# A change to a kernel

A Trainium2 kernel in Tile for eight cores. Each change is traced through the code before it is run; then its result is given, and at the end why.

## The inputs

From the reference program:

~~~python
kernel_name = 'mk_flamingo_gated_d1_seqx_r4_a6f72b'
~~~

The reference program's inputs, by name, type and shape, before any split over the cores:

~~~text
x: bfloat16 [4, 512, 512]
ctx_512: bfloat16 [4, 512, 128]
g_xattn: bfloat16 [1]
g_ffn: bfloat16 [1]
L0_xattn_W_k: bfloat16 [128, 128]
L0_xattn_b_k: bfloat16 [128]
L0_xattn_ln_gamma: bfloat16 [512]
L0_xattn_ln_beta: bfloat16 [512]
L0_ffn_gate_weight: bfloat16 [8, 512]
L0_ffn_w_gate: bfloat16 [8, 352, 512]
L0_ffn_w_up: bfloat16 [8, 352, 512]
L0_ffn_w_down: bfloat16 [8, 512, 352]
L0_ffn_sw_gate: bfloat16 [704, 512]
L0_ffn_sw_up: bfloat16 [704, 512]
L0_ffn_sw_down: bfloat16 [512, 704]
~~~

## The kernel

This version passes the check below.

~~~python
from concourse import bass, mybir
from concourse.libnrt import (
    PhysicalAddress,
    get_dma_mask_from_physical,
    logical_to_physical_core_id,
)
F32 = mybir.dt.float32
BF = mybir.dt.bfloat16
I32 = mybir.dt.int32
ALU = mybir.AluOpType
ACTF = mybir.ActivationFunctionType
AX = mybir.AxisListType
C8 = ("core_a", "core_b", "hbm")
E, CAP = 8, 128
ROUND = 128
FT = (128, 128, 96)
S512 = 512 ** -0.5
def input_shard_spec():
    return {
        "x": (("core_a", "core_b"), "hbm", None),
        "ctx_512": (("core_a", "core_b"), None, None),
        "L0_ffn_w_gate": (C8, None, None),
        "L0_ffn_w_up": (C8, None, None),
        "L0_ffn_w_down": (C8, None, None),
        "L0_ffn_sw_gate": ("hbm", ("core_a", "core_b")),
        "L0_ffn_sw_up": ("hbm", ("core_a", "core_b")),
        "L0_ffn_sw_down": (("core_a", "core_b"), "hbm"),
    }
def flat(ap):
    n = len(ap.shape) - 1
    names = " ".join("abcd"[:n])
    return ap.rearrange(f"p {names} -> p ({names})") if n > 1 else ap
def flat8(ap):
    n = len(ap.shape) - 2
    names = " ".join("abcd"[:n])
    return ap.rearrange(f"p r {names} -> p r ({names})") if n > 1 else ap
def kernel(tc, ins, outs):
    with tc.sbuf_pool(name="sb", bufs=1) as sb, tc.psum_pool(name="pm", bufs=1) as pmm, tc.manual_schedule():
        body(tc, ins, outs[0], sb, pmm)
def body(tc, ins, out, sb, pmm):
    nc = tc.nc
    V, S, G, PE, SP = nc.vector, nc.scalar, nc.gpsimd, nc.tensor, nc.sync
    def tile(shape, dt, name):
        return sb.tile(shape, dt, name=name)
    mm = [pmm.tile([128, 512], F32, name=f"mm{i}") for i in range(5)]
    tw = pmm.tile([128, 512], F32, name="tw")
    acc = [pmm.tile([128, 512], F32, name=f"acc{i}") for i in range(2)]
    turn = [0]
    def bank():
        turn[0] += 1
        return mm[turn[0] % 5]
    def bf(t):
        return t[:].bitcast(BF)
    x_sb = tile([128, 2, 512], BF, "x_sb")
    ctx_sb = tile([128, 4, 128], BF, "ctx_sb")
    w_sb = tile([128, 128], BF, "w_sb")
    gb = tile([1, 2, 512], BF, "gb")
    gx = tile([128, 2], BF, "gx")
    gw_sb = tile([8, 512], BF, "gw_sb")
    sg_sb = tile([88, 4, 128], BF, "sg_sb")
    su_sb = tile([88, 4, 128], BF, "su_sb")
    sd_sb = tile([128, 352], BF, "sd_sb")
    wg_sb = tile([128, 3, 512], BF, "wg_sb")
    wu_sb = tile([128, 3, 512], BF, "wu_sb")
    wd_sb = tile([128, 4, 352], BF, "wd_sb")
    SP.dma_start(out=ctx_sb[:], in_=ins["ctx_512"][0].rearrange("(p m) c -> p m c", m=4))
    SP.dma_start(out=x_sb[:], in_=ins["x"][0].rearrange("(i p) h -> p i h", p=128))
    SP.dma_start(out=sg_sb[:], in_=ins["L0_ffn_sw_gate"].rearrange("(p m) h -> p m h", m=4))
    SP.dma_start(out=su_sb[:], in_=ins["L0_ffn_sw_up"].rearrange("(p m) h -> p m h", m=4))
    SP.dma_start(out=gb[:, 0, :], in_=ins["L0_xattn_ln_gamma"][:].unsqueeze(0))
    SP.dma_start(out=gb[:, 1, :], in_=ins["L0_xattn_ln_beta"][:].unsqueeze(0))
    SP.dma_start(out=sd_sb[:], in_=ins["L0_ffn_sw_down"][:, :])
    for m in range(3):
        for dst, nm in ((wg_sb, "L0_ffn_w_gate"), (wu_sb, "L0_ffn_w_up")):
            SP.dma_start(out=dst[0:FT[m], m, :], in_=ins[nm][0, 128 * m:128 * m + FT[m], :])
    SP.dma_start(out=wd_sb[:], in_=ins["L0_ffn_w_down"][0].rearrange("(c p) f -> p c f", p=128))
    ident = tile([128, 128], BF, "ident")
    onesm = tile([128, 128], BF, "onesm")
    ones1 = tile([128, 128], BF, "ones1")
    neg1 = tile([1, 128], BF, "neg1")
    nhalf = tile([128, 1], F32, "nhalf")
    warm = tile([128, 1], F32, "warm")
    nonem = tile([128, 1], BF, "nonem")
    utri = tile([128, 128], BF, "utri")
    iota = tile([128, 512], F32, "iota")
    iotab = tile([128, CAP], BF, "iotab")
    iotah = tile([128, 512], mybir.dt.float16, "iotah")
    gT = tile([128, 3, E * CAP], BF, "gT")
    yT = tile([128, 4, 512 + CAP], BF, "yT")
    xs = tile([128, 4, E * CAP], BF, "xs")
    mS = tile([128, 2, 352], BF, "mS")
    mSD = tile([128, 384], BF, "mSD")
    sb_su = tile([128, 3, 256], BF, "su")
    mG = [tile([128, 4, 2, fm], BF, f"mG{m}") for m, fm in enumerate(FT)]
    mD = [tile([128, 384], BF, f"mD{h}") for h in range(4)]
    aS = tile([128, 8, 2, 352], BF, "aS")
    aSD = tile([128, 8, 3, 128], BF, "aSD")
    aGt = [tile([128, 64 * fm + 128 - fm], BF, f"aG{m}") for m, fm in enumerate(FT)]
    aG = [t[:, 0:64 * fm].rearrange("p (r f) -> p r f", r=8) for t, fm in zip(aGt, FT)]
    aD = [tile([128, 8, 3, 128], BF, f"aD{h}") for h in range(4)]
    o_sb = tile([128, 4, 256], BF, "o_sb")
    o_all = tile([128, 4, 8, 256], BF, "o_all")
    V.memset(ident[:], 0.0)
    V.memset(nhalf[:], -0.5)
    V.memset(onesm[:], 1.0 / 512)
    V.memset(nonem[:], -1.0 / 512)
    V.memset(ones1[:], 1.0)
    V.memset(neg1[:], -1.0)
    V.memset(acc[0][96:128, 128:192], 0.0)
    V.memset(aGt[2][:, 64 * 96:], 0.0)
    for n in (3, 4, 1):
        V.memset(mm[n][:], 0.0)
    S.activation(warm[:], nhalf[:], ACTF.Exp)
    for n in (2, 0):
        S.activation(mm[n][:], nhalf[:, 0:1].to_broadcast([128, 512]), ACTF.Copy, scale=0.0)
    G.affine_select(out=ident[:], in_=ident[:], compare_op=ALU.not_equal, fill=1.0, base=0,
                    pattern=[[-1, 128]], channel_multiplier=1)
    G.dma_start(out=w_sb[:], in_=ins["L0_xattn_W_k"][:, :])
    G.dma_start(out=gx[:, 0:1], in_=ins["g_xattn"][:].unsqueeze(0).to_broadcast([128, 1]))
    G.dma_start(out=gx[:, 1:2], in_=ins["g_ffn"][:].unsqueeze(0).to_broadcast([128, 1]))
    G.dma_start(out=gw_sb[:], in_=ins["L0_ffn_gate_weight"][:, :])
    pieces = [(flat(mS[:]), flat8(aS[:]))] + [(flat(mG[m][:]), aG[m]) for m in range(3)] + \
        [(mD[h][:], flat8(aD[h][:])) for h in range(2)] + [(mSD[:], flat8(aSD[:]))] + \
        [(mD[h][:], flat8(aD[h][:])) for h in range(2, 4)]
    with tc.collective(replica_groups=[list(range(8))], shared_outs=[a for _, a in pieces] + [o_all[:]],
                       sems=len(pieces) + 6) as cc:
        def gather(n):
            m_, a_ = pieces[n]
            inc = cc.remote_dma_broadcast_einops(a_, m_, remote_sem=cc.sems[n], repeat="R p f -> S p R f")
            cc.wait_inc(cc.sems[n], inc, acquire=[a_])
        for _ in range(17):
            PE.matmul(acc[1][:, 0:128], onesm[:], ones1[:], start=True, stop=True)
        xT = tile([128, 4, 256], BF, "xT")
        p_x = [bf(bank()), bf(bank())]
        xv = x_sb[:].rearrange("p i (q m) -> p i m q", m=4)
        def x_T(u):
            for m in range(2):
                for i in range(2):
                    PE.transpose(p_x[u][:, m * 256 + i * 128:m * 256 + i * 128 + 128], xv[:, i, 2 * u + m, :], ident[:])
            S.copy(xT[:, 2 * u:2 * u + 2, :].rearrange("p a b -> p (a b)"), p_x[u][:, 0:512])
        p_mean = bank()
        for m in range(4):
            PE.matmul(p_mean[:, 128:129], ctx_sb[:, m, :], nonem[:], start=(m == 0), stop=(m == 3))
        for m in range(4):
            PE.matmul(p_mean[:, 0:128], onesm[:], ctx_sb[:, m, :], start=(m == 0), stop=(m == 3))
        cmean = tile([128, 129], F32, "cmean")
        V.tensor_copy(cmean[:], p_mean[:, 0:129])
        p_c = bf(bank())
        for m in range(4):
            PE.transpose(p_c[:, m * 128:(m + 1) * 128], ctx_sb[:, m, :], ident[:])
        ctxcT = tile([128, 512], BF, "ctxcT")
        S.activation(ctxcT[:].rearrange("c (p m) -> c m p", m=4), p_c[:, 0:512].rearrange("c (m p) -> c m p", m=4),
                     ACTF.Identity, bias=cmean[:, 128:129])
        ctxc = tile([128, 4, 128], BF, "ctxc")
        V.tensor_tensor(ctxc[:], ctx_sb[:], cmean[:, 0:128].unsqueeze(1).to_broadcast([128, 4, 128]), ALU.subtract)
        x_T(0)
        p_a = bank()
        PE.matmul(p_a[:, 0:128], w_sb[:], w_sb[:], start=True, stop=True)
        a_sb = tile([128, 128], BF, "a_sb")
        V.tensor_copy(a_sb[:], p_a[:, 0:128])
        st = [tile([128, 6], F32, f"st{i}") for i in range(2)]
        mv = [tile([128, 2], F32, f"mv{i}") for i in range(2)]
        epsb = [tile([128, 1], F32, f"epsb{i}") for i in range(2)]
        m2 = [tile([128, 1], F32, f"m2{i}") for i in range(2)]
        nb = [tile([128, 1], F32, f"nb{i}") for i in range(2)]
        V.bn_stats(st[0][:], x_sb[:, 0, :])
        x_T(1)
        p_u, p_ac = mm[0], acc[0]
        PE.matmul(p_ac[:], a_sb[:], ctxcT[:], start=True, stop=True)
        acT = tile([128, 512], BF, "acT")
        V.tensor_copy(acT[:], p_ac[:])
        p = bf(tw)
        for q, t in enumerate((sg_sb, su_sb)):
            for m in range(4):
                o = q * 352 + m * 88
                PE.transpose(p[:, o:o + 88], t[:, m, :], ident[0:88, 0:88])
        S.copy(mS[:].rearrange("c q (p m) -> c q m p", m=4), p[:, 0:704].rearrange("c (q m p) -> c q m p", q=2, m=4))
        gather(0)
        for m in range(4):
            PE.matmul(p_u[:, 0:256], ctxc[:, m, :], xT[:, m, :], start=(m == 0), stop=(m == 3))
        ngam, nbet = tile([128, 512], BF, "ngam"), mm[2]
        for q, t in enumerate((mm[1], nbet)):
            PE.matmul(t[:], neg1[:], gb[:, q, :], start=True, stop=True)
        uT = tile([128, 256], BF, "uT")
        S.copy(uT[:], p_u[:, 0:256])
        tg = tile([128, 2], F32, "tg")
        S.activation(tg[:], gx[:], ACTF.Tanh)
        tgx, tgf = tg[:, 0:1], tg[:, 1:2]
        V.bn_stats(st[1][:], x_sb[:, 1, :])
        for i in range(2):
            V.bn_aggr(mv[i][:], st[i][:])
        for i in range(2):
            V.tensor_scalar(epsb[i][:], mv[i][:, 1:2], 1e-5, 512e-6, ALU.add, ALU.mult)
        for i in range(2):
            V.scalar_tensor_tensor(m2[i][:], tgx, 1.0 / 512, mv[i][:, 0:1], ALU.mult, ALU.add)
        for i in range(2):
            V.tensor_scalar(nb[i][:], m2[i][:], -S512, None, ALU.mult)
        def gate_up_T(m, t):
            fm = FT[m]
            p = bf(t)
            for k in range(4):
                for q, w in enumerate((wg_sb, wu_sb)):
                    o = (k * 2 + q) * fm
                    PE.transpose(p[:, o:o + fm], w[0:fm, m, k * 128:(k + 1) * 128], ident[0:fm, 0:fm])
            return flat(mG[m][:]), p[:, 0:8 * fm]
        def down_T(src, dst, t, o):
            p = bf(t)
            for m, fm in enumerate(FT):
                PE.transpose(p[0:fm, o + m * 128:o + (m + 1) * 128], src[:, 128 * m:128 * m + fm], ident[:])
            return dst[:], p[:, o:o + 384]
        p_s = [mm[3], mm[4]]
        p_w = mm[0]
        turn[0] = 0
        def spin(n, t=p_w):
            for _ in range(n):
                PE.matmul(t[:], a_sb[:], acT[:], start=True, stop=True)
        for i in range(2):
            PE.matmul(p_s[i][:], uT[:, i * 128:(i + 1) * 128], acT[:], start=True, stop=True)
        dG = [gate_up_T(m, (acc[1], tw, acc[0])[m]) for m in range(3)]
        r, ssq = [], []
        for i in range(2):
            q_ = tile([128, 1], F32, f"ssq{i}")
            S.activation(xs[:, i, 0:512], p_s[i][:], ACTF.Square, scale=S512, accum_out=q_[:])
            ssq.append(q_)
            if i == 0:
                S.copy(ngam[:], mm[1][:])
        S.copy(*dG[0])
        for i in range(2):
            v = tile([128, 1], F32, f"v{i}")
            V.tensor_scalar(v[:], ssq[i][:], epsb[i][:], None, ALU.add)
            r_ = tile([128, 1], F32, f"r{i}")
            G.tensor_tensor(r_[:], v[:], nhalf[:], ALU.pow)
            r.append(r_)
        gather(1)
        G.affine_select(out=utri[:], in_=ones1[:], compare_op=ALU.is_gt, fill=0.0, base=0,
                        pattern=[[1, 128]], channel_multiplier=-1)
        G.iota(iota[:], pattern=[[1, 512]], base=0, channel_multiplier=0, allow_small_or_imprecise_dtypes=True)
        G.tensor_scalar_add(iotab[:], iota[:, 0:CAP], 1.0)
        G.tensor_copy(iotah[:], iota[:])
        zt = [tile([128, 512], F32, f"zt{i}") for i in range(2)]
        ex = [tile([128, 512], F32, f"ex{i}") for i in range(2)]
        x2 = tile([128, 2, 512], F32, "x2")
        xhi = tile([128, 2, 512], BF, "xhi")
        xlo = tile([128, 2, 512], BF, "xlo")
        xhT = tile([128, 4, 256], BF, "xhT")
        xlT = tile([128, 4, 256], BF, "xlT")
        nmx = [tile([128, 1], F32, f"mx{i}") for i in range(2)]
        sm = [tile([128, 1], F32, f"sm{i}") for i in range(2)]
        rs = [tile([128, 1], F32, f"rs{i}") for i in range(2)]
        var = [tile([128, 1], F32, f"var{i}") for i in range(2)]
        vv = [tile([128, 1], F32, f"vv{i}") for i in range(2)]
        r2 = [tile([128, 1], F32, f"r2{i}") for i in range(2)]
        nm = [tile([128, 1], F32, f"nm{i}") for i in range(2)]
        def logit(i):
            V.scalar_tensor_tensor(zt[i][:], p_s[i][:], r[i][:], ngam[:], ALU.mult, ALU.mult)
        def top(i):
            V.tensor_tensor_reduce(zt[i][:], zt[i][:], nbet[:], 1.0, 3.0e38, ALU.add, ALU.min, nmx[i][:])
            S.activation(ex[i][:], zt[i][:], ACTF.Exp, scale=-1.0, bias=nmx[i][:], accum_out=sm[i][:])
        def ratio(i):
            V.reciprocal(rs[i][:], sm[i][:])
            V.tensor_mul(rs[i][:], rs[i][:], tgx)
        def residual(i):
            V.scalar_tensor_tensor(x2[:, i, :], ex[i][:], rs[i][:], x_sb[:, i, :], ALU.mult, ALU.add)
        def square(i):
            S.activation(xs[:, 2 + i, 0:512], x2[:, i, :], ACTF.Square, scale=S512, bias=nb[i][:], accum_out=var[i][:])
        def rstd(i):
            V.tensor_scalar_add(vv[i][:], var[i][:], 1e-5)
            G.tensor_tensor(r2[i][:], vv[i][:], nhalf[:], ALU.pow)
        def norm(i):
            V.tensor_scalar(xhi[:, i, :], x2[:, i, :], m2[i][:], r2[i][:], ALU.subtract, ALU.mult)
        def norm32(i):
            S.activation(ex[i][:], x2[:, i, :], ACTF.Identity, scale=r2[i][:], bias=nm[i][:])
        def shift(i):
            V.scalar_tensor_tensor(nm[i][:], m2[i][:], -1.0, r2[i][:], ALU.mult, ALU.mult)
        p_h = [bf(bank()), bf(bank())]
        def xhi_T(i):
            for k in range(4):
                PE.transpose(p_h[i][:, k * 128:(k + 1) * 128], xhi[:, i, k * 128:(k + 1) * 128], ident[:])
        def xh_evac(i):
            (S.copy, V.tensor_copy)[i](xhT[:, :, i * 128:(i + 1) * 128],
                                       p_h[i][:, 0:512].rearrange("p (k t) -> p k t", k=4))
        logit(0)
        dD = [down_T(wd_sb[:, h, :], mD[h], acc[1], 384 * h) for h in range(2)]
        top(0)
        S.copy(*dG[1])
        S.copy(*dD[0])
        gather(2)
        logit(1)
        spin(10)
        dD += [down_T(wd_sb[:, 2 + h, :], mD[2 + h], tw, 384 * h) for h in range(2)]
        gwT = tile([128, 4, 8], BF, "gwT")
        p_g = bf(tw)[:, 1024 - 32:1024]
        for k in range(4):
            PE.transpose(p_g[:, k * 8:(k + 1) * 8], gw_sb[:, k * 128:(k + 1) * 128], ident[0:8, 0:8])
        spin(6)
        ratio(0)
        residual(0)
        square(0)
        top(1)
        rstd(0)
        S.copy(*dG[2])
        gather(3)
        S.copy(*dD[1])
        shift(0)
        norm(0)
        xhi_T(0)
        xh_evac(0)
        ratio(1)
        residual(1)
        square(1)
        spin(2)
        rstd(1)
        norm32(0)
        shift(1)
        norm(1)
        norm32(1)
        S.activation(warm[:], var[1][:], ACTF.Silu)
        G.memset(gT[96:128, 2, :], 0.0)
        for h in range(4):
            G.memset(yT[:, h, :], 0.0)
        gs = tile([128, 6, 256], BF, "gs")
        aSDv = aSD[:].rearrange("p (c s) t h -> p s t c h", s=2)
        sl = [tile([128, 512], BF, f"sl{i}") for i in range(4)]
        nsl = [0]
        su = sb_su
        def silu(pg, rows):
            nsl[0] = (nsl[0] + 1) % 4
            o = sl[nsl[0]][0:rows, 0:pg.shape[1]]
            S.activation(o, pg[0:rows, :], ACTF.Silu)
            return o
        def shared(ft, i):
            n = FT[ft]
            b = bank()
            for q in range(2):
                for half in range(2):
                    o = q * 256 + half * 128
                    for k in range(4):
                        PE.matmul(b[0:n, o:o + 128], aS[:, 2 * k + half, q, ft * 128:ft * 128 + n],
                                  xhT[:, k, i * 128:(i + 1) * 128], start=(k == 0), stop=(k == 3))
            s_ = silu(b[:, 0:256], n)
            o = gs[0:n, 2 * ft:2 * ft + 2, i * 128:(i + 1) * 128]
            u = b[0:n, 256:512]
            eng = V
            if i == 1:
                S.copy(su[0:n, ft, :], u)
                u, eng = su[0:n, ft, :], G
            return lambda: eng.tensor_tensor(o, s_.rearrange("p (a b) -> p a b", a=2),
                                             u.rearrange("p (a b) -> p a b", a=2), ALU.mult)
        mul00 = shared(0, 0)
        V.tensor_tensor(xlo[:, 0, :], ex[0][:], xhi[:, 0, :], ALU.subtract)
        mul10 = shared(1, 0)
        xhi_T(1)
        xh_evac(1)
        V.tensor_tensor(xlo[:, 1, :], ex[1][:], xhi[:, 1, :], ALU.subtract)
        V.tensor_copy(flat(gwT[:]), p_g)
        dSD = down_T(sd_sb, mSD, acc[0], 0)
        mul20 = shared(2, 0)
        gather(4)
        gather(5)
        p_l = bf(bank())
        for i in range(2):
            for k in range(4):
                PE.transpose(p_l[:, i * 512 + k * 128:i * 512 + (k + 1) * 128], xlo[:, i, k * 128:(k + 1) * 128], ident[:])
        V.tensor_copy(xlT[:].rearrange("p k (i t) -> p i k t", i=2), p_l.rearrange("p (i k t) -> p i k t", i=2, k=4))
        mul00()
        mul10()
        mul01 = shared(0, 1)
        mul20()
        for i in range(2):
            for n, src in enumerate((xhT, xlT)):
                for k in range(4):
                    PE.matmul(acc[1][:, i * 8:i * 8 + 8], src[:, k, i * 128:(i + 1) * 128], gwT[:, k, :],
                              start=(n == 0 and k == 0), stop=(n == 1 and k == 3))
        S.copy(*dSD)
        S.copy(*dD[2])
        S.copy(*dD[3])
        lg = tile([128, 2, 8], F32, "lg")
        V.tensor_copy(flat(lg[:]), acc[1][:, 0:16])
        m8 = tile([128, 2, 8], F32, "m8")
        i8 = tile([128, 2, 8], mybir.dt.uint32, "i8")
        for i in range(2):
            V.max(out=m8[:, i, :], in_=lg[:, i, :])
        for i in range(2):
            V.max_index(out=i8[:, i, :], in_max=m8[:, i, :], in_values=lg[:, i, :])
        els = tile([128, 2, 2, 2, 8], F32, "els")
        es = els[:, 0]
        iota8 = iota[:, 0:8].unsqueeze(1).unsqueeze(1).to_broadcast([128, 2, 2, 8])
        pick = i8[:, :, 0:2].rearrange("p i s -> p s i").unsqueeze(3).to_broadcast([128, 2, 2, 8])
        for q, op in enumerate((ALU.is_equal, ALU.is_gt)):
            V.tensor_tensor(els[:, q], iota8, pick, op)
        mx2 = tile([128, 2, 2, 8], BF, "mx2")
        V.tensor_tensor(mx2[:].rearrange("p i q e -> p q i e"), els[:, :, 0], els[:, :, 1], ALU.add)
        dd = tile([128, 2, 8], F32, "dd")
        V.tensor_tensor(dd[:], m8[:], m8[:, :, 0:1].to_broadcast([128, 2, 8]), ALU.subtract)
        th = tile([128, 2, 8], F32, "th")
        S.activation(flat(th[:]), flat(dd[:]), ACTF.Tanh, scale=0.5)
        mul01()
        mul11 = shared(1, 1)
        p_pos = acc[1][:, 64:96]
        PE.matmul(p_pos[:, 0:8], utri[:], mx2[:, 0, 0, :], start=True, stop=True)
        PE.matmul(p_pos[:, 8:16], ones1[:], mx2[:, 0, 0, :], start=True, stop=False)
        PE.matmul(p_pos[:, 8:16], utri[:], mx2[:, 1, 0, :], start=False, stop=True)
        for i in range(2):
            PE.matmul(p_pos[:, 16:32], ones1[:], mx2[:, i].rearrange("p a b -> p (a b)"),
                      start=(i == 0), stop=(i == 1))
        mul21 = shared(2, 1)
        P = tile([128, 2, 8, CAP], BF, "P")
        pc = p_pos[:, 0:16].rearrange("p (i e) -> p i e", i=2)
        pmb = tile([128, 2, 8], BF, "pmb")
        V.scalar_tensor_tensor(pmb[:], pc, 1.0, mx2[:, :, 0, :], ALU.add, ALU.mult)
        pmf = tile([128, 8], F32, "pmf")
        V.scalar_tensor_tensor(pmf[:], pc[:, 1, :], 1.0, mx2[:, 1, 0, :], ALU.add, ALU.mult)
        tab = tile([1, 24], I32, "tab")
        V.tensor_scalar(tab[:, 0:8], p_pos[0:1, 16:24], 1.0, float(ROUND), ALU.max, ALU.min)
        for i, hf in ((0, 0), (1, 0), (0, 1)):
            V.tensor_tensor(P[:, i, 4 * hf:4 * hf + 4], iotab[:].unsqueeze(1).to_broadcast([128, 4, CAP]),
                            pmb[:, i, 4 * hf:4 * hf + 4].unsqueeze(2).to_broadcast([128, 4, CAP]), ALU.is_equal)
        for e in range(4, 8):
            G.tensor_scalar(P[:, 1, e, :], iotab[:], pmf[:, e:e + 1], None, ALU.is_equal)
        V.tensor_copy(tab[:, 8:16], p_pos[0:1, 24:32])
        pos = tile([128, 32], F32, "pos")
        V.tensor_copy(pos[:], p_pos)
        over = tile([1, 1], F32, "over")
        V.tensor_reduce(over[:], p_pos[0:1, 16:24], AX.X, ALU.max)
        V.tensor_scalar(tab[:, 16:17], over[:], float(ROUND), None, ALU.is_gt)
        pv = pos[:, 0:16].rearrange("p (i e) -> p i e", i=2)
        el = tile([128, 2, 8], F32, "el")
        hm = tile([128, 2, 8], F32, "hm")
        V.tensor_scalar(hm[:], th[:], -1.0, 1.0, ALU.mult, ALU.add)
        V.tensor_scalar_add(el[:], th[:], 1.0)
        V.reciprocal(hm[:], hm[:])
        gather(6)
        mul11()
        mul21()
        _, cnts = nc.values_load_multi_w_load_instructions(
            tab[0:1, 0:8], engines=[mybir.EngineType.PE], min_val=1, max_val=ROUND,
            skip_runtime_bounds_check_because="the table is clamped to this range where it is written")
        srs = [PE.shape_register(e) for e in range(8)]
        for e0, e1 in ((0, 3), (3, 6), (6, 8)):
            PE.move_shape(srs[e0:e1], [[(1, cnts[e])] for e in range(e0, e1)])
        for hf in range(2):
            for k in range(4):
                p_d = bank()
                for ee in range(4):
                    e = 4 * hf + ee
                    for i in range(2):
                        PE.matmul(p_d[:, ee * CAP:(ee + 1) * CAP].shape_from_register(srs[e]),
                                  xhi[:, i, k * 128:(k + 1) * 128], P[:, i, e, :].shape_from_register(srs[e]),
                                  start=(i == 0), stop=(i == 1), skip_group_check=True)
                (S.copy, V.tensor_copy)[k % 2](xs[:, k, hf * 512:(hf + 1) * 512], p_d[:])
        def gate_up(m, hf, by_pool=False):
            fm = FT[m]
            pg, pu = bank(), bank()
            for q, dst in enumerate((pg, pu)):
                for ee in range(4):
                    e = 4 * hf + ee
                    for k in range(4):
                        w0 = ((e * 4 + k) * 2 + q) * fm
                        PE.matmul(dst[:, ee * CAP:(ee + 1) * CAP].shape_from_register(srs[e]),
                                  aGt[m][:, w0:w0 + 128],
                                  xs[:, k, e * CAP:(e + 1) * CAP].shape_from_register(srs[e]),
                                  start=(k == 0), stop=(k == 3), skip_group_check=True)
            s_ = silu(pg, fm)
            o = gT[0:fm, m, hf * 512:(hf + 1) * 512]
            if by_pool:
                u = sb_su[0:fm, 0:2, :].rearrange("p a b -> p (a b)")
                S.copy(u, pu[0:fm, :])
                G.tensor_tensor(o, s_[0:fm, :], u, ALU.mult)
            else:
                V.tensor_tensor(o, s_[0:fm, :], pu[0:fm, :], ALU.mult)
        Wm = tile([128, 2, 512], BF, "Wm")
        wab = [zt[i // 2][:].bitcast(BF)[:, 512 * (i % 2):512 * (i % 2) + 512] for i in range(4)]
        def weigh(i):
            for s in range(2):
                V.tensor_scalar(wab[2 * i + s], iotah[:], gp[:, s, i:i + 1], wm[:, s, i:i + 1],
                                        ALU.is_equal, ALU.mult)
            G.tensor_add(Wm[:, i, :], wab[2 * i], wab[2 * i + 1])
        pm2 = tile([128, 2, 8], BF, "pm2")
        wt = tile([128, 2, 2, 8], F32, "wt")
        def second_round(ba, bb):
            bas = xlT[:, :, 0:128]
            gas = xlT[:, 0:3, 128:256]
            P2 = P[:, :, 0, :]
            V.tensor_scalar_add(pm2[:], pmb[:], -float(ROUND))
            V.tensor_tensor(wt[:].rearrange("p s i e -> p (s i) e"), es[:].rearrange("p s i e -> p (s i) e"),
                            wv[:].rearrange("p s i -> p (s i)").unsqueeze(2).to_broadcast([128, 4, 8]), ALU.mult)
            V.tensor_tensor(wt[:, 0], wt[:, 0], wt[:, 1], ALU.add)
            with tc.For_i(0, 8, 1) as e:
                V.tensor_tensor(P2, iotab[:].unsqueeze(1).to_broadcast([128, 2, CAP]),
                                pm2[:, :, bass.ds(e, 1)].to_broadcast([128, 2, CAP]), ALU.is_equal)
                for k in range(4):
                    for i in range(2):
                        PE.matmul(ba[:, k * CAP:(k + 1) * CAP], xhi[:, i, k * 128:(k + 1) * 128], P2[:, i, :],
                                  start=(i == 0), stop=(i == 1), skip_group_check=True)
                V.tensor_copy(bas, ba[:].rearrange("p (k n) -> p k n", k=4))
                for m, fm in enumerate(FT):
                    for q, t in enumerate((ba, bb)):
                        for k in range(4):
                            PE.matmul(t[0:fm, m * CAP:(m + 1) * CAP],
                                      aGt[m][:, bass.ds(e * (8 * fm) + (k * 2 + q) * fm, fm)], bas[:, k, :],
                                      start=(k == 0), stop=(k == 3), skip_group_check=True)
                for r, c0, c1 in ((128, 0, 2), (96, 2, 3)):
                    S.activation(sl[0][0:r, c0 * CAP:c1 * CAP], ba[0:r, c0 * CAP:c1 * CAP], ACTF.Silu)
                    V.tensor_tensor(gas[0:r, c0:c1, :],
                                    sl[0][0:r, c0 * CAP:c1 * CAP].rearrange("p (m n) -> p m n", n=CAP),
                                    bb[0:r, c0 * CAP:c1 * CAP].rearrange("p (m n) -> p m n", n=CAP), ALU.mult)
                for h in range(4):
                    for m, fm in enumerate(FT):
                        PE.matmul(ba[:, h * 128:(h + 1) * 128], gas[0:fm, m, :],
                                  aD[h][0:fm, bass.ds(e, 1), m, :], start=(m == 0), stop=(m == 2),
                                  skip_group_check=True)
                V.tensor_copy(xlo[:, 0, :], ba[:])
                V.tensor_tensor(P2, P2, wt[:, 0, :, bass.ds(e, 1)].to_broadcast([128, 2, CAP]), ALU.mult)
                for i in range(2):
                    PE.transpose(bf(bb)[:, i * 128:(i + 1) * 128], P2[:, i, :], ident[:])
                V.tensor_copy(xlo[:, 1, 0:256], bf(bb)[:, 0:256])
                for i, t in enumerate((ba, bb)):
                    PE.matmul(t[:], xlo[:, 1, i * 128:(i + 1) * 128], xlo[:, 0, :], start=True, stop=True)
                    V.scalar_tensor_tensor(x2[:, i, :], t[:], tgf, x2[:, i, :], ALU.mult, ALU.add)
        y = tile([128, 4, 512], BF, "y")
        WT = tile([128, 4, 256], BF, "WT")
        def down(h, hf):
            p_y = bank()
            for ee in range(4):
                e = 4 * hf + ee
                for m in range(3):
                    PE.matmul(p_y[:, ee * CAP:(ee + 1) * CAP].shape_from_register(srs[e]),
                              aD[h][:, e, m, :],
                              gT[:, m, e * CAP:(e + 1) * CAP].shape_from_register(srs[e]),
                              start=(m == 0), stop=(m == 2), skip_group_check=True)
            return p_y
        def pack(h, hf, p_y, ees=range(4)):
            for ee in ees:
                e = 4 * hf + ee
                (V.tensor_copy, S.copy)[h % 2](yT[:, h, bass.ds(offs[h % 2][e], CAP)],
                                               p_y[:, ee * CAP:(ee + 1) * CAP])
        def unpack(h):
            p = bf(bank() if h % 2 else tw)[:, 0:512]
            for s in range(4):
                PE.transpose(p[:, s * 128:(s + 1) * 128], yT[:, h, s * 128:(s + 1) * 128], ident[:])
            (V.tensor_copy, S.copy)[h % 2](y[:, :, h * 128:(h + 1) * 128], p.rearrange("p (s t) -> p s t", s=4))
        def combine(c):
            for i in range(2):
                for s in range(4):
                    PE.matmul(acc[i][:, c * 256:(c + 1) * 256], WT[:, s, i * 128:(i + 1) * 128],
                              y[:, s, c * 256:(c + 1) * 256], start=False, stop=(s == 3), skip_group_check=True)
        def finish(c):
            for i in range(2):
                V.scalar_tensor_tensor(o_sb[:, 2 * c + i, :], acc[i][:, c * 256:(c + 1) * 256], tgf,
                                       x2[:, i, c * 256:(c + 1) * 256], ALU.mult, ALU.add)
        def shared_down(c):
            for i in range(2):
                for t in range(6):
                    n = FT[t // 2]
                    PE.matmul(acc[i][:, c * 256:(c + 1) * 256], gs[0:n, t, i * 128:(i + 1) * 128],
                              aSDv[0:n, t % 2, t // 2, 2 * c:2 * c + 2], start=(t == 0), stop=False,
                              skip_group_check=True)
        gather(7)
        z8 = tile([128, 2], F32, "z8")
        den = tile([128, 2], F32, "den")
        wv = tile([128, 2, 2], F32, "wv")
        t1 = tile([128, 2, 2, 8], F32, "t1")
        t2 = tile([128, 2, 2, 8], F32, "t2")
        lp = tile([128, 2, 2], F32, "lp")
        op = tile([128, 2, 2], F32, "op")
        gp = tile([128, 2, 2], F32, "gp")
        wm = tile([128, 2, 2], F32, "wm")
        V.tensor_mul(el[:], el[:], hm[:])
        V.tensor_tensor(t1[:, 0], es[:, 0], pv, ALU.mult)
        V.tensor_reduce(z8[:], el[:], AX.X, ALU.add)
        V.tensor_tensor(t1[:, 1], es[:, 1], pv, ALU.mult)
        V.scalar_tensor_tensor(den[:], z8[:], 1e-20, el[:, :, 1], ALU.mult, ALU.add)
        V.tensor_tensor(t2[:].rearrange("p a b e -> p (a b) e"), es[:].rearrange("p a b e -> p (a b) e"),
                        pos[:, 24:32].unsqueeze(1).to_broadcast([128, 4, 8]), ALU.mult)
        V.tensor_scalar_add(den[:], den[:], 1.0)
        V.tensor_reduce(lp[:], t1[:], AX.X, ALU.add)
        gate_up(0, 0)
        V.reciprocal(wv[:, 0, :], den[:])
        V.tensor_reduce(op[:], t2[:], AX.X, ALU.add)
        V.tensor_mul(wv[:, 1, :], wv[:, 0, :], el[:, :, 1])
        V.tensor_add(gp[:], lp[:], op[:])
        V.scalar_tensor_tensor(wm[:], lp[:], float(ROUND), wv[:], ALU.is_lt, ALU.mult)
        gate_up(1, 0)
        weigh(0)
        gate_up(2, 0)
        _, flag = nc.values_load_multi_w_load_instructions(
            tab[0:1, 16:17], min_val=0, max_val=1, skip_runtime_bounds_check_because="the result of a comparison")
        offs = []
        for eng in (mybir.EngineType.DVE, mybir.EngineType.Activation):
            _, o = nc.values_load_multi_w_load_instructions(
                tab[0:1, 8:16], engines=[eng], min_val=0, max_val=512,
                skip_runtime_bounds_check_because="prefix sums of at most 512 assignments")
            offs.append(o)
        gather(8)
        gate_up(0, 1, True)
        weigh(1)
        p00 = down(0, 0)
        pack(0, 0, p00)
        gate_up(1, 1)
        p10 = down(1, 0)
        pack(1, 0, p10)
        gate_up(2, 1)
        p_wt = bf(tw)
        for s in range(4):
            for i in range(2):
                PE.transpose(p_wt[:, s * 256 + i * 128:s * 256 + (i + 1) * 128], Wm[:, i, s * 128:(s + 1) * 128],
                             ident[:])
        S.copy(flat(WT[:]), p_wt)
        with tc.If(flag[0] != 0, preferred_fallthrough_block=False):
            second_round(mm[(turn[0] - 1) % 5], tw)
        p01 = down(0, 1)
        pack(0, 1, p01)
        p11 = down(1, 1)
        pack(1, 1, p11)
        shared_down(0)
        unpack(0)
        unpack(1)
        p20 = down(2, 0)
        pack(2, 0, p20, (0, 1, 2))
        p30 = down(3, 0)
        p21 = down(2, 1)
        pack(3, 0, p30)
        combine(0)
        finish(0)
        pack(2, 0, p20, (3,))
        p31 = down(3, 1)
        pack(2, 1, p21)
        pack(3, 1, p31)
        shared_down(1)
        unpack(2)
        unpack(3)
        combine(1)
        finish(1)
        ov = out[:, :, :].rearrange("b (q i p) (c h) -> p c i (b q) h", q=2, i=2, p=128, c=2)
        whole, lo, hi = slice(0, 128), slice(0, 64), slice(64, 128)
        parts = [(0, whole), (1, whole), (2, lo), (2, hi), (3, lo), (3, hi)]
        for arm in tc.SwitchCoreId([mybir.EngineType.Pool, mybir.EngineType.SP]):
            me = arm.logical % 8
            here = int(arm) % 128
            phys = [logical_to_physical_core_id(arm.logical - me + k, arm.node_id_4 & 1, trn_type="TRN2")
                    for k in range(8)]
            to = PhysicalAddress.from_phys(phys[0], node_id=arm.node_id_4)
            for j, (n, r) in enumerate(parts):
                s = cc.sems[len(pieces) + j]
                if me:
                    cc.remote_dma(o_all[r, n, me], o_sb[r, n], remote_sem=s, pid=to.pnc, routing_id=to.rid,
                                  dma_engine_mask=get_dma_mask_from_physical(here, phys[0]))
                else:
                    if n % 2 == 0 and r.start == 0:
                        for i in range(2):
                            SP.dma_start(out=ov[:, n // 2, i, 0], in_=o_sb[:, n + i])
                    cc.wait_entry_barrier(synchronizes=[o_all[r, n]])
                    total = sum(bin(get_dma_mask_from_physical(phys[k], here)).count("1") for k in range(1, 8))
                    cc.wait_inc(s, total, acquire=[o_all[r, n, 1:8]])
                    SP.dma_start(out=ov[r, n // 2, n % 2, 1:8], in_=o_all[r, n, 1:8])
~~~

## The check

Each version is built for the chip and then run in the instruction-level simulator with its race detector on. The run must end, and the outputs must be finite and agree with the reference within bounds. A version can fail by a data race, a semaphore race, a deadlock, NaN or inf, wrong values, a read of memory that it has not written, or a refusal by the build. The simulator fills memory that was never written with NaN and refuses most reads of bytes that still belong to an earlier tile. Tile gives a tile its slot at its first write; tiles of one tag take their slots in the order in which the code first writes them, while other ready work may be reordered; a deadlock over slots is found when the kernel is built.

## Change 1, to the kernel above

~~~diff
--- before.py
+++ after.py
@@ -225,19 +225,24 @@
             if i == 0:
                 S.copy(ngam[:], mm[1][:])
         S.copy(*dG[0])
-        for i in range(2):
+        def rsim(i):
             v = tile([128, 1], F32, f"v{i}")
             V.tensor_scalar(v[:], ssq[i][:], epsb[i][:], None, ALU.add)
             r_ = tile([128, 1], F32, f"r{i}")
             G.tensor_tensor(r_[:], v[:], nhalf[:], ALU.pow)
             r.append(r_)
+        rsim(0)
+        zt = [tile([128, 512], F32, f"zt{i}") for i in range(2)]
+        def logit(i):
+            V.scalar_tensor_tensor(zt[i][:], p_s[i][:], r[i][:], ngam[:], ALU.mult, ALU.mult)
+        logit(0)
+        rsim(1)
         gather(1)
         G.affine_select(out=utri[:], in_=ones1[:], compare_op=ALU.is_gt, fill=0.0, base=0,
                         pattern=[[1, 128]], channel_multiplier=-1)
         G.iota(iota[:], pattern=[[1, 512]], base=0, channel_multiplier=0, allow_small_or_imprecise_dtypes=True)
         G.tensor_scalar_add(iotab[:], iota[:, 0:CAP], 1.0)
         G.tensor_copy(iotah[:], iota[:])
-        zt = [tile([128, 512], F32, f"zt{i}") for i in range(2)]
         ex = [tile([128, 512], F32, f"ex{i}") for i in range(2)]
         x2 = tile([128, 2, 512], F32, "x2")
         xhi = tile([128, 2, 512], BF, "xhi")
@@ -251,8 +256,6 @@
         vv = [tile([128, 1], F32, f"vv{i}") for i in range(2)]
         r2 = [tile([128, 1], F32, f"r2{i}") for i in range(2)]
         nm = [tile([128, 1], F32, f"nm{i}") for i in range(2)]
-        def logit(i):
-            V.scalar_tensor_tensor(zt[i][:], p_s[i][:], r[i][:], ngam[:], ALU.mult, ALU.mult)
         def top(i):
             V.tensor_tensor_reduce(zt[i][:], zt[i][:], nbet[:], 1.0, 3.0e38, ALU.add, ALU.min, nmx[i][:])
             S.activation(ex[i][:], zt[i][:], ACTF.Exp, scale=-1.0, bias=nmx[i][:], accum_out=sm[i][:])
@@ -277,42 +280,40 @@
             for k in range(4):
                 PE.transpose(p_h[i][:, k * 128:(k + 1) * 128], xhi[:, i, k * 128:(k + 1) * 128], ident[:])
         def xh_evac(i):
-            (S.copy, V.tensor_copy)[i](xhT[:, :, i * 128:(i + 1) * 128],
-                                       p_h[i][:, 0:512].rearrange("p (k t) -> p k t", k=4))
-        logit(0)
+            V.tensor_copy(xhT[:, :, i * 128:(i + 1) * 128],
+                          p_h[i][:, 0:512].rearrange("p (k t) -> p k t", k=4))
+        def part(d, a, b):
+            S.copy(d[0][:, a:b], d[1][:, a:b])
         dD = [down_T(wd_sb[:, h, :], mD[h], acc[1], 384 * h) for h in range(2)]
         top(0)
-        S.copy(*dG[1])
-        S.copy(*dD[0])
-        gather(2)
+        part(dG[1], 0, 512)
         logit(1)
+        top(1)
+        ratio(0)
+        residual(0)
+        square(0)
+        part(dG[1], 512, 1024)
         spin(10)
         dD += [down_T(wd_sb[:, 2 + h, :], mD[2 + h], tw, 384 * h) for h in range(2)]
         gwT = tile([128, 4, 8], BF, "gwT")
         p_g = bf(tw)[:, 1024 - 32:1024]
         for k in range(4):
             PE.transpose(p_g[:, k * 8:(k + 1) * 8], gw_sb[:, k * 128:(k + 1) * 128], ident[0:8, 0:8])
-        spin(6)
-        ratio(0)
-        residual(0)
-        square(0)
-        top(1)
+        spin(1)
+        ratio(1)
+        residual(1)
+        square(1)
         rstd(0)
-        S.copy(*dG[2])
-        gather(3)
-        S.copy(*dD[1])
+        rstd(1)
+        gather(2)
         shift(0)
         norm(0)
         xhi_T(0)
-        xh_evac(0)
-        ratio(1)
-        residual(1)
-        square(1)
-        spin(2)
-        rstd(1)
         norm32(0)
         shift(1)
         norm(1)
+        xh_evac(0)
+        xhi_T(1)
         norm32(1)
         S.activation(warm[:], var[1][:], ACTF.Silu)
         G.memset(gT[96:128, 2, :], 0.0)
@@ -346,36 +347,38 @@
                 u, eng = su[0:n, ft, :], G
             return lambda: eng.tensor_tensor(o, s_.rearrange("p (a b) -> p a b", a=2),
                                              u.rearrange("p (a b) -> p a b", a=2), ALU.mult)
+        p_l = bf(bank())
+        def xlo_T(i):
+            for k in range(4):
+                PE.transpose(p_l[:, i * 512 + k * 128:i * 512 + (k + 1) * 128], xlo[:, i, k * 128:(k + 1) * 128],
+                             ident[:])
+        def low(i):
+            V.tensor_tensor(xlo[:, i, :], ex[i][:], xhi[:, i, :], ALU.subtract)
+        low(0)
+        xh_evac(1)
+        low(1)
         mul00 = shared(0, 0)
-        V.tensor_tensor(xlo[:, 0, :], ex[0][:], xhi[:, 0, :], ALU.subtract)
+        xlo_T(0)
         mul10 = shared(1, 0)
-        xhi_T(1)
-        xh_evac(1)
-        V.tensor_tensor(xlo[:, 1, :], ex[1][:], xhi[:, 1, :], ALU.subtract)
+        xlo_T(1)
         V.tensor_copy(flat(gwT[:]), p_g)
-        dSD = down_T(sd_sb, mSD, acc[0], 0)
+        mul00()
+        S.copy(*dG[2])
+        gather(3)
+        V.tensor_copy(xlT[:].rearrange("p k (i t) -> p i k t", i=2), p_l.rearrange("p (i k t) -> p i k t", i=2, k=4))
         mul20 = shared(2, 0)
-        gather(4)
-        gather(5)
-        p_l = bf(bank())
-        for i in range(2):
-            for k in range(4):
-                PE.transpose(p_l[:, i * 512 + k * 128:i * 512 + (k + 1) * 128], xlo[:, i, k * 128:(k + 1) * 128], ident[:])
-        V.tensor_copy(xlT[:].rearrange("p k (i t) -> p i k t", i=2), p_l.rearrange("p (i k t) -> p i k t", i=2, k=4))
-        mul00()
         mul10()
-        mul01 = shared(0, 1)
-        mul20()
+        p_lg = acc[1][:, 400:416]
         for i in range(2):
             for n, src in enumerate((xhT, xlT)):
                 for k in range(4):
-                    PE.matmul(acc[1][:, i * 8:i * 8 + 8], src[:, k, i * 128:(i + 1) * 128], gwT[:, k, :],
+                    PE.matmul(p_lg[:, i * 8:i * 8 + 8], src[:, k, i * 128:(i + 1) * 128], gwT[:, k, :],
                               start=(n == 0 and k == 0), stop=(n == 1 and k == 3))
-        S.copy(*dSD)
-        S.copy(*dD[2])
-        S.copy(*dD[3])
+        mul20()
+        S.copy(*dD[0])
+        gather(4)
         lg = tile([128, 2, 8], F32, "lg")
-        V.tensor_copy(flat(lg[:]), acc[1][:, 0:16])
+        V.tensor_copy(flat(lg[:]), p_lg)
         m8 = tile([128, 2, 8], F32, "m8")
         i8 = tile([128, 2, 8], mybir.dt.uint32, "i8")
         for i in range(2):
@@ -394,15 +397,17 @@
         V.tensor_tensor(dd[:], m8[:], m8[:, :, 0:1].to_broadcast([128, 2, 8]), ALU.subtract)
         th = tile([128, 2, 8], F32, "th")
         S.activation(flat(th[:]), flat(dd[:]), ACTF.Tanh, scale=0.5)
-        mul01()
-        mul11 = shared(1, 1)
-        p_pos = acc[1][:, 64:96]
+        mul01 = shared(0, 1)
+        p_pos = acc[1][:, 416:448]
         PE.matmul(p_pos[:, 0:8], utri[:], mx2[:, 0, 0, :], start=True, stop=True)
         PE.matmul(p_pos[:, 8:16], ones1[:], mx2[:, 0, 0, :], start=True, stop=False)
         PE.matmul(p_pos[:, 8:16], utri[:], mx2[:, 1, 0, :], start=False, stop=True)
         for i in range(2):
             PE.matmul(p_pos[:, 16:32], ones1[:], mx2[:, i].rearrange("p a b -> p (a b)"),
                       start=(i == 0), stop=(i == 1))
+        mul11 = shared(1, 1)
+        dSD = down_T(sd_sb, mSD, acc[0], 0)
+        S.copy(*dD[1])
         mul21 = shared(2, 1)
         P = tile([128, 2, 8, CAP], BF, "P")
         pc = p_pos[:, 0:16].rearrange("p (i e) -> p i e", i=2)
@@ -417,21 +422,16 @@
                             pmb[:, i, 4 * hf:4 * hf + 4].unsqueeze(2).to_broadcast([128, 4, CAP]), ALU.is_equal)
         for e in range(4, 8):
             G.tensor_scalar(P[:, 1, e, :], iotab[:], pmf[:, e:e + 1], None, ALU.is_equal)
-        V.tensor_copy(tab[:, 8:16], p_pos[0:1, 24:32])
         pos = tile([128, 32], F32, "pos")
-        V.tensor_copy(pos[:], p_pos)
         over = tile([1, 1], F32, "over")
-        V.tensor_reduce(over[:], p_pos[0:1, 16:24], AX.X, ALU.max)
-        V.tensor_scalar(tab[:, 16:17], over[:], float(ROUND), None, ALU.is_gt)
         pv = pos[:, 0:16].rearrange("p (i e) -> p i e", i=2)
         el = tile([128, 2, 8], F32, "el")
         hm = tile([128, 2, 8], F32, "hm")
-        V.tensor_scalar(hm[:], th[:], -1.0, 1.0, ALU.mult, ALU.add)
-        V.tensor_scalar_add(el[:], th[:], 1.0)
-        V.reciprocal(hm[:], hm[:])
-        gather(6)
+        gather(5)
+        mul01()
         mul11()
         mul21()
+        gather(6)
         _, cnts = nc.values_load_multi_w_load_instructions(
             tab[0:1, 0:8], engines=[mybir.EngineType.PE], min_val=1, max_val=ROUND,
             skip_runtime_bounds_check_because="the table is clamped to this range where it is written")
@@ -448,6 +448,16 @@
                                   xhi[:, i, k * 128:(k + 1) * 128], P[:, i, e, :].shape_from_register(srs[e]),
                                   start=(i == 0), stop=(i == 1), skip_group_check=True)
                 (S.copy, V.tensor_copy)[k % 2](xs[:, k, hf * 512:(hf + 1) * 512], p_d[:])
+        S.copy(*dSD)
+        S.copy(*dD[2])
+        S.copy(*dD[3])
+        V.tensor_copy(tab[:, 8:16], p_pos[0:1, 24:32])
+        V.tensor_copy(pos[:], p_pos)
+        V.tensor_reduce(over[:], p_pos[0:1, 16:24], AX.X, ALU.max)
+        V.tensor_scalar(tab[:, 16:17], over[:], float(ROUND), None, ALU.is_gt)
+        V.tensor_scalar(hm[:], th[:], -1.0, 1.0, ALU.mult, ALU.add)
+        V.tensor_scalar_add(el[:], th[:], 1.0)
+        V.reciprocal(hm[:], hm[:])
         def gate_up(m, hf, by_pool=False):
             fm = FT[m]
             pg, pu = bank(), bank()
@@ -555,7 +565,6 @@
                     PE.matmul(acc[i][:, c * 256:(c + 1) * 256], gs[0:n, t, i * 128:(i + 1) * 128],
                               aSDv[0:n, t % 2, t // 2, 2 * c:2 * c + 2], start=(t == 0), stop=False,
                               skip_group_check=True)
-        gather(7)
         z8 = tile([128, 2], F32, "z8")
         den = tile([128, 2], F32, "den")
         wv = tile([128, 2, 2], F32, "wv")
@@ -581,8 +590,9 @@
         V.tensor_add(gp[:], lp[:], op[:])
         V.scalar_tensor_tensor(wm[:], lp[:], float(ROUND), wv[:], ALU.is_lt, ALU.mult)
         gate_up(1, 0)
+        gather(7)
+        gate_up(0, 1, True)
         weigh(0)
-        gate_up(2, 0)
         _, flag = nc.values_load_multi_w_load_instructions(
             tab[0:1, 16:17], min_val=0, max_val=1, skip_runtime_bounds_check_because="the result of a comparison")
         offs = []
@@ -591,14 +601,10 @@
                 tab[0:1, 8:16], engines=[eng], min_val=0, max_val=512,
                 skip_runtime_bounds_check_because="prefix sums of at most 512 assignments")
             offs.append(o)
+        gate_up(1, 1)
+        weigh(1)
         gather(8)
-        gate_up(0, 1, True)
-        weigh(1)
-        p00 = down(0, 0)
-        pack(0, 0, p00)
-        gate_up(1, 1)
-        p10 = down(1, 0)
-        pack(1, 0, p10)
+        gate_up(2, 0)
         gate_up(2, 1)
         p_wt = bf(tw)
         for s in range(4):
@@ -607,26 +613,29 @@
                              ident[:])
         S.copy(flat(WT[:]), p_wt)
         with tc.If(flag[0] != 0, preferred_fallthrough_block=False):
-            second_round(mm[(turn[0] - 1) % 5], tw)
+            second_round(mm[(turn[0] + 1) % 5], tw)
+        p00 = down(0, 0)
         p01 = down(0, 1)
+        pack(0, 0, p00)
         pack(0, 1, p01)
+        p10 = down(1, 0)
         p11 = down(1, 1)
+        pack(1, 0, p10)
         pack(1, 1, p11)
+        unpack(0)
         shared_down(0)
-        unpack(0)
         unpack(1)
-        p20 = down(2, 0)
-        pack(2, 0, p20, (0, 1, 2))
-        p30 = down(3, 0)
-        p21 = down(2, 1)
-        pack(3, 0, p30)
         combine(0)
         finish(0)
-        pack(2, 0, p20, (3,))
+        p20 = down(2, 0)
+        p21 = down(2, 1)
+        pack(2, 0, p20)
+        pack(2, 1, p21)
+        shared_down(1)
+        p30 = down(3, 0)
         p31 = down(3, 1)
-        pack(2, 1, p21)
+        pack(3, 0, p30)
         pack(3, 1, p31)
-        shared_down(1)
         unpack(2)
         unpack(3)
         combine(1)
~~~

### Trace

1. The diff, hunk by hunk.
- `rsim(i)` wraps the rstd code. `zt` and `logit` move up, and `logit(0)` falls between `rsim(0)` and `rsim(1)`. Touches `p_s` (mm3, mm4), `r`, `ngam`.
- `xh_evac` always uses V. `part` splits the copy of `dG[1]` (tw to mG1). The softmax and norm calls are reordered, `gather(2)` moves down, and `spin` counts change (mm0).
- `p_l` takes its bank earlier, `low` and `xlo_T` are new, and the shared calls, `S.copy(*dG[2])`, `gather(3)` and `gather(4)` are reordered. `S.copy(*dSD)`, `dD[2]` and `dD[3]` leave this place.
- Logits go to `acc[1][:, 400:416]` and positions to `acc[1][:, 416:448]`. `dSD` transposes into acc0 later, and `S.copy(*dD[1])` comes after them.
- `gather(5)` and `gather(6)` stand around `mul01`, `mul11`, `mul21`. The copies of `dSD`, `dD[2]`, `dD[3]` and the small V work on `tab`, `pos`, `hm`, `el` follow the dispatch loop.
- `gather(7)`, `gather(8)`, the `gate_up`, `weigh`, `down`, `pack` and `unpack` calls are reordered, and the bank index of `second_round` becomes `turn[0] + 1`.

2. Is `logit(0)` fed? It reads `r[0]`, appended in `rsim(0)`; `ngam`, written by `S.copy(ngam[:], mm[1][:])` above; and `p_s[0]`, written by PE above. `zt` exists before the call, and the later users `top` and `wab` still find it. `tensor_scalar` and `pow` keep their engines. This closes on `rsim(0)` preceding `logit(0)`.

3. Mixed PSUM contents of acc1. `dD[0]` and `dD[1]` occupy bf16 columns 0 to 767, which are fp32 columns 0 to 383. `p_lg` is 400 to 415 and `p_pos` 416 to 447, so the late `S.copy(*dD[1])` reads bytes those matmuls do not write. A matmul with start clears bits, not data, over its bank, as the Trainium skill's PSUM page says; the transposed data therefore survive. The p_lg group for i=0 ends before the i=1 start, and each `p_pos` group also closes before the next one opens. No loss.

4. acc0 and tw. `dG[2]` fills acc0 bf16 0 to 767; `S.copy(*dG[2])` comes before `dSD = down_T(sd_sb, mSD, acc[0], 0)`. The next write to acc0 is `shared_down(0)`, after `S.copy(*dSD)`. In tw both `part(dG[1], ...)` calls precede the `dD +=` transposes; `p_g` holds bf16 992 to 1023 and `dD[2]`, `dD[3]` hold 0 to 767. Both are copied out before the `p_wt` transposes. Clean.

5. Bank turns. After `turn[0] = 0`, `p_h` is mm1 and mm2, and `p_l` is mm3. shared(0,0) mm4, (1,0) mm0, (2,0) mm1, (0,1) mm2, (1,1) mm3, (2,1) mm4. Is mm1 free for (2,0)? `xh_evac(0)` stands earlier. mm2 for (0,1): `xh_evac(1)` stands earlier. mm3 for (1,1): the `xlT` copy stands earlier. mm4 for (2,1): `mul00()` stands earlier. `nbet` is mm2, last read by `top(1)`, ahead of `xhi_T(1)`.

6. Turns 10 to 17 are dispatch: mm0, 1, 2, 3, 4, 0, 1, 2. `mul10()` and `mul20()` read mm0 and mm1 earlier, and the i=1 calls read their banks through `S.copy(su...)`. gate_up then takes (0,0) mm3/mm4, (1,0) mm0/mm1, (0,1) mm2/mm3, (1,1) mm4/mm0, (2,0) mm1/mm2, (2,1) mm3/mm4. `turn` is 29, so `mm[(turn[0] + 1) % 5]` is mm0, whose last content was `pu` of (1,1), already read by V. down(0,0) takes mm0 afterwards. The changed index is right.

7. The silu slots: 00 uses sl1, 10 sl2, 20 sl3, 01 sl0, 11 sl1, 21 sl2. `mul00()` precedes the reuse of sl1 and `mul10()` that of sl2. No slot is rewritten ahead of its reader in program order.

8. Packing. Each `pack` writes CAP columns at `offs[e]`, so the stale tail of expert e must be overwritten by expert e+1. New order: pack(0,0), pack(0,1); pack(1,0), pack(1,1); likewise for 2 and 3. Ascending e is kept, and every unpack follows both halves. `combine(0)` runs after `shared_down(0)` and before the start of `shared_down(1)`, so the clearing of bits in acc0 and acc1 does no harm to a half still accumulating.

9. The gathers: is every source written before it is sent? `pieces` gives 0 mS; 1, 2, 3 mG0 to mG2; 4, 5 mD0 and mD1; 6 mSD; 7, 8 mD2 and mD3.
- gather(1): `S.copy(*dG[0])` above.
- gather(2): both parts, 0 to 511 and 512 to 1023, which together cover 8·128 columns.
- gather(3): `S.copy(*dG[2])` directly above.
- gather(4): `S.copy(*dD[0])` above.
- gather(5): `S.copy(*dD[1])`, before `mul21 = shared(2, 1)`.
- gather(7), gather(8): `S.copy(*dD[2])` and `S.copy(*dD[3])` after dispatch, and both gathers come later.
- gather(6): sends `mSD[:]`. It stands after `mul21()`, before `values_load` and the dispatch loop.

10. Who writes mSD before gather(6)? `dSD = down_T(sd_sb, mSD, acc[0], 0)` issues only PE transposes into acc0 and returns `dst[:], p[:, o:o + 384]`; nothing there writes mSD. The only writer is `S.copy(*dSD)`. The diff removes it from its place before `lg` and adds it after the dispatch loop, below `gather(6)`. No memset of mSD exists. So the first access to mSD in program order is the read by `remote_dma_broadcast_einops(a_, m_, ...)`.

11. Can dependency tracking repair this? The tracker orders accesses in the order they are written, so the later `S.copy` becomes a write after that read and waits for the send. The broadcast therefore reads 128 × 384 bf16 that nothing has filled, on every core and every schedule. If the read ran on, NaN would reach `aSD`, then `shared_down` and the outputs, but the read comes first.

12. Remaining moved reads: `tab[:, 16:17]`, `tab[:, 8:16]`, `pos`, `hm` and `el` are written after dispatch and before `el` times `hm`, the flag load and the offset loads. `tab[:, 0:8]` keeps its early writer, before the `cnts` load. These close.

13. Weighing: banks, PSUM groups, slots and pack order hold. The one fault is `gather(6)` ahead of `S.copy(*dSD)`, certain on every schedule: a read of a tile never written. NaN in the outputs would be only its consequence, so the forecast is the unwritten read.

Verdict before the run: it reads memory that it has not written, or goes out of bounds (chance of passing: 3 in 100).

### Result

The version read memory that it had not written, or went out of bounds.

~~~text
concourse.bass_interp.WorkerFailure: Worker process crashed during simulation: 1 (exit code 1), 2 (exit code 1), 3 (exit code 1), 4 (exit code 1), 5 (exit code 1), 6 (exit code 1), 7 (exit code 1), 8 (exit code 1)
Worker 1 raised RuntimeError: Attempt to read data for sbuf tensor mSD_151 (id: 33) accessed memory that's uninitialized
(The other workers' errors are in this exception's `raised`, and on stderr.)
~~~

## Trying a fix

Steps 9 to 11 found this fault: `mSD_151` in the message is `mSD`, which `gather(6)` sends before `S.copy(*dSD)` fills it. The send must follow that copy; moving `gather(6)` there leaves the change's late evacuations in place.

~~~diff
--- before.py
+++ after.py
@@ -432,5 +432,4 @@
         mul11()
         mul21()
-        gather(6)
         _, cnts = nc.values_load_multi_w_load_instructions(
             tab[0:1, 0:8], engines=[mybir.EngineType.PE], min_val=1, max_val=ROUND,
@@ -450,4 +449,5 @@
                 (S.copy, V.tensor_copy)[k % 2](xs[:, k, hf * 512:(hf + 1) * 512], p_d[:])
         S.copy(*dSD)
+        gather(6)
         S.copy(*dD[2])
         S.copy(*dD[3])
~~~

The copy fills all 384 columns of `mSD` from acc0 before the send reads them, and `shared_down`, the reader of `aSD`, still comes later than the announced count. Semaphore slots and totals stay the same, and no memory is added. The risk left is a fault elsewhere in the large reordering that the early crash hid; the bank, slot and packing orders recounted from the code show none, so a pass is likely. Chance of passing: 88 in 100.

The patched version passed the check.

The pass confirms that the broadcast of `mSD` now follows its fill; it does not prove the code on a chip, where the patched version was not run. The patch cures the fault with no more order than the data needs, and keeps the late evacuations. It gives up the early place of `gather(6)`, ahead of dispatch. Moving `S.copy(*dSD)` back above that gather would be the other place to mend.

## Why change 1 failed

The rule that decides the case comes from the check's statement: a version may not read memory that it has not written. Tile orders accesses as the code writes them, so a copy placed after a send cannot feed it. Before the change, `S.copy(*dSD)` stood above `lg`, well ahead of `gather(6)`.

A chip would be harmed too (not run): by the code, old SBUF bytes would go into every core's `aSD`, which `shared_down` multiplies into the output.

The trace in hindsight. The forecast was right. Steps 9 and 10 decided it: step 9 found that `gather(6)` precedes the dispatch loop, and step 10 that `S.copy(*dSD)` is the only writer of `mSD` and now stands after that loop. Step 11 gave the order of events that the message bears out.

Recounted and matching the code: `dD[0]` and `dD[1]` fill fp32 columns 0 to 383 of `acc[1]`; dispatch uses turns 10 to 17; `turn[0]` is 29 at `second_round`, which gives mm0.

The patched version changes only the place of `gather(6)` and passes, which settles for the simulator the bank, silu slot and packing doubts of steps 3 to 8 on the path that ran. `second_round`, with the bank index of step 6, executes only where `flag[0]` is not zero, and nothing printed shows whether it was. The NaN consequence in step 11 was not run.

To carry over. When a PSUM evacuation is moved later in a reordering, find every read of its destination tile, sends included, and check that the copy still precedes it; a helper that returns a destination and source pair has written nothing to the destination.
